# Layer-norm statistics for the later token blocks moved from VectorE to ScalarE accumulator outputs, with a deeper pool for the small tiles

A Trainium2 kernel in Tile, reviewed for correctness before it was run.

## The reference

~~~python
import numpy as np
import jax
import jax.numpy as jnp
def _softmax(x, axis=-1):
    return jax.nn.softmax(x, axis=axis)
def _gelu(x):
    return jax.nn.gelu(x, approximate=True)
def _silu(x):
    return jax.nn.silu(x)
def _sigmoid(x):
    return jax.nn.sigmoid(x)
def _layernorm(x, axis=-1, eps=1e-05):
    m = jnp.mean(x, axis=axis, keepdims=True)
    v = jnp.var(x, axis=axis, keepdims=True)
    return (x - m) / jnp.sqrt(v + eps)
def _scatter_add(tgt, idx, src, axis=0):
    return tgt.at[idx].add(src)
def _segment_sum(src, seg, n):
    return jax.ops.segment_sum(src, seg, n)
kernel_name = 'mk_prb_d1_jaxref_r8_fd708a'
def setup_inputs(seed: int=0):
    np.random.seed(seed)
    _w = jnp.asarray
    def _L0_attn_setup():
        import jax, jax.numpy as jnp
        import numpy as np
        N_HEADS = 16
        LOCAL_WINDOW = 64
        ROPE_BASE = 10000.0
        def _rotate_half(x):
            x1 = x[..., 0::2]
            x2 = x[..., 1::2]
            return jnp.stack((-x2, x1), axis=-1).reshape(x.shape)
        def _rope_cache(T, hd, dtype):
            half = hd // 2
            inv_freq = 1.0 / ROPE_BASE ** (jnp.arange(half, dtype=dtype) / half)
            t = jnp.arange(T, dtype=dtype)
            freqs = t[:, None] * inv_freq[None, :]
            cos = jnp.repeat(jnp.cos(freqs), 2, axis=-1)
            sin = jnp.repeat(jnp.sin(freqs), 2, axis=-1)
            return (cos, sin)
        key = jax.random.key(seed)
        k1, k2, k3, k4 = jax.random.split(key, 4)
        B, T, C = (2, 256, 128)
        x = jax.random.normal(k1, (B, T, C), dtype=jnp.float32)
        Wqkv = jax.random.normal(k2, (3 * C, C), dtype=jnp.float32) * 0.02
        Wproj = jax.random.normal(k3, (C, C), dtype=jnp.float32) * 0.02
        bproj = jax.random.normal(k4, (C,), dtype=jnp.float32) * 0.02
        return {'x': x, 'Wqkv': Wqkv, 'Wproj': Wproj, 'bproj': bproj}
    _L0_attn_in = _L0_attn_setup()
    def _L0_ffn_setup():
        import jax, jax.numpy as jnp
        import numpy as np
        NUM_EXPERTS = 8
        TOP_K = 2
        D = 128
        H = 4 * D
        B, S = (4, 256)
        key = jax.random.key(seed)
        ks = jax.random.split(key, 8)
        s = 0.02
        return {'x': jax.random.normal(ks[0], (B, S, D), dtype=jnp.float32), 'gate_w': jax.random.normal(ks[1], (NUM_EXPERTS, D), dtype=jnp.float32) * s, 'gate_b': jnp.zeros((NUM_EXPERTS,), dtype=jnp.float32), 'w1': jax.random.normal(ks[2], (NUM_EXPERTS, D, H), dtype=jnp.float32) * s, 'b1': jnp.zeros((NUM_EXPERTS, H), dtype=jnp.float32), 'w2': jax.random.normal(ks[3], (NUM_EXPERTS, H, D), dtype=jnp.float32) * s, 'b2': jnp.zeros((NUM_EXPERTS, D), dtype=jnp.float32)}
    _L0_ffn_in = _L0_ffn_setup()
    _d = {'L0_attn_x': _L0_attn_in['x'], 'L0_attn_Wqkv': _L0_attn_in['Wqkv'], 'L0_attn_Wproj': _L0_attn_in['Wproj'], 'L0_attn_bproj': _L0_attn_in['bproj'], 'L0_ffn_gate_w': _L0_ffn_in['gate_w'], 'L0_ffn_gate_b': _L0_ffn_in['gate_b'], 'L0_ffn_w1': _L0_ffn_in['w1'], 'L0_ffn_b1': _L0_ffn_in['b1'], 'L0_ffn_w2': _L0_ffn_in['w2'], 'L0_ffn_b2': _L0_ffn_in['b2']}
    _x0 = _d['L0_attn_x']
    _d['L0_attn_x'] = jax.random.normal(jax.random.fold_in(jax.random.key(seed), 1), (32, 256, 128), dtype=_x0.dtype)
    del _x0
    return _d
def reference(L0_attn_x, L0_attn_Wqkv, L0_attn_Wproj, L0_attn_bproj, L0_ffn_gate_w, L0_ffn_gate_b, L0_ffn_w1, L0_ffn_b1, L0_ffn_w2, L0_ffn_b2):
    def _L0_attn_ref(x, Wqkv, Wproj, bproj):
        import jax, jax.numpy as jnp
        import numpy as np
        N_HEADS = 16
        LOCAL_WINDOW = 64
        ROPE_BASE = 10000.0
        def _rotate_half(x):
            x1 = x[..., 0::2]
            x2 = x[..., 1::2]
            return jnp.stack((-x2, x1), axis=-1).reshape(x.shape)
        def _rope_cache(T, hd, dtype):
            half = hd // 2
            inv_freq = 1.0 / ROPE_BASE ** (jnp.arange(half, dtype=dtype) / half)
            t = jnp.arange(T, dtype=dtype)
            freqs = t[:, None] * inv_freq[None, :]
            cos = jnp.repeat(jnp.cos(freqs), 2, axis=-1)
            sin = jnp.repeat(jnp.sin(freqs), 2, axis=-1)
            return (cos, sin)
        B, T, C = x.shape
        H = N_HEADS
        hd = C // H
        qkv = (x @ Wqkv.T).reshape(B, T, 3, H, hd).transpose(2, 0, 3, 1, 4)
        q, k, v = (qkv[0], qkv[1], qkv[2])
        cos, sin = _rope_cache(T, hd, x.dtype)
        cos = cos[None, None]
        sin = sin[None, None]
        q = q * cos + _rotate_half(q) * sin
        k = k * cos + _rotate_half(k) * sin
        scale = 1.0 / jnp.sqrt(jnp.asarray(hd, dtype=x.dtype))
        scores = jnp.einsum('bhqd,bhkd->bhqk', q, k) * scale
        i = jnp.arange(T)[:, None]
        j = jnp.arange(T)[None, :]
        allow = (j <= i) & (jnp.abs(i - j) <= LOCAL_WINDOW)
        scores = jnp.where(allow[None, None], scores, jnp.asarray(-jnp.inf, dtype=x.dtype))
        attn = jax.nn.softmax(scores, axis=-1)
        y = jnp.einsum('bhqk,bhkd->bhqd', attn, v)
        y = y.transpose(0, 2, 1, 3).reshape(B, T, C)
        return y @ Wproj.T + bproj
    def _L0_ffn_ref(x, gate_w, gate_b, w1, b1, w2, b2):
        import jax, jax.numpy as jnp
        import numpy as np
        NUM_EXPERTS = 8
        TOP_K = 2
        D = 128
        H = 4 * D
        B, S = (4, 256)
        orig_shape = x.shape
        xf = x.reshape(-1, orig_shape[-1])
        gates = xf @ gate_w.T + gate_b
        weights, indices = jax.lax.top_k(gates, TOP_K)
        weights = jax.nn.softmax(weights, axis=-1)
        out = jnp.zeros_like(xf)
        for e in range(NUM_EXPERTS):
            w_e = jnp.sum(weights * (indices == e), axis=-1, keepdims=True)
            h = jax.nn.gelu(xf @ w1[e] + b1[e], approximate=False)
            out = out + w_e * (h @ w2[e] + b2[e])
        return out.reshape(orig_shape)
    x = L0_attn_x
    xn = _layernorm(x, axis=-1)
    x = x + _L0_attn_ref(xn, L0_attn_Wqkv, L0_attn_Wproj, L0_attn_bproj) + _L0_ffn_ref(xn, L0_ffn_gate_w, L0_ffn_gate_b, L0_ffn_w1, L0_ffn_b1, L0_ffn_w2, L0_ffn_b2)
    return x
_drawn_inputs = setup_inputs
def setup_inputs(seed=0):
    import zlib
    import numpy as np
    out = dict(_drawn_inputs(seed))
    spreads = {'L0_ffn_gate_b': (0.0, 0.1), 'L0_ffn_b1': (0.0, 0.48), 'L0_ffn_b2': (0.0, 0.1)}
    factors = {'L0_attn_Wqkv': 6.39, 'L0_attn_Wproj': 6.27, 'L0_attn_bproj': 2.773}
    for name, (base, spread) in spreads.items():
        noise = np.random.default_rng([zlib.crc32(name.encode()), seed]).standard_normal(out[name].shape)
        drawn = base * np.exp(spread * noise) if base else spread * noise
        out[name] = jnp.asarray(drawn.astype(out[name].dtype))
    for name, factor in factors.items():
        out[name] = (out[name] * factor).astype(out[name].dtype)
    return out
~~~

## The kernel before

This version passed the check below.

Parts that the change does not touch are left out, as marked.

~~~python
import math
from contextlib import ExitStack
import numpy as np
import concourse.bass as bass
import concourse.tile as tile
from concourse import mybir
from concourse.masks import make_identity
from concourse._compat import with_exitstack
F32 = mybir.dt.float32
I32 = mybir.dt.int32
BF16 = mybir.dt.bfloat16
AF = mybir.ActivationFunctionType
ALU = mybir.AluOpType
AX = mybir.AxisListType
PSUM = bass.MemoryType.PSUM
P = 128
NH = 16
HD = 8
WIN = 64
T = 256
NE = 8
EPS = 1e-5
ROPE_BASE = 10000.0
NEG = -1.0e30
TB = 512
NT = TB // P
BT = 256
NF, NHB, NHU = 57, 21, 14
NB = NF + NHB
HT = BT // 2
ER = 8192 + HT
NI = NHB - NHU
NG = 4
HB = 64
NR = HB + 12
C_COS = 0
C_SIN = 256
C_HEAD = 512
C_MQ = 516
C_MK = 772
C_PICK = 964
C_PRE = 1220
C_TIE = 1348
C_NUM = 1356
C_BASE = 1364
C_RUN = C_BASE + NE
C_BLK = C_RUN + 17 * NE
C_AT = C_BLK + NB
C_ROW = C_AT + NB
C_VOID = C_ROW + 128
C_ALL = C_VOID + 15
ROW = 130
def constants():
    f = np.float32
    c = np.zeros((P, C_ALL), f)
    p = np.arange(P)
    e = np.arange(NE)
    c[:, C_PRE : C_PRE + P] = p[:, None] < p[None, :]
    c[:, C_TIE : C_TIE + NE] = NE - e
    c[:, C_HEAD : C_HEAD + 4] = (p % 4)[:, None] == np.arange(4)[None, :]
    c[:, C_NUM : C_NUM + NE] = e
    n = np.arange(NB)
    c[:, C_BLK : C_BLK + NB] = np.where(n < NF, n, n - NF)
    c[:, C_AT : C_AT + NB] = np.where(n < NF, BT * n, HT * (n - NF - NHU) + NE * ER)
    c[:, C_ROW : C_ROW + 128] = p[:, None] + P * np.arange(128)[None, :]
    c[:, C_BASE : C_BASE + NE] = ER * e
    c[:, C_RUN : C_RUN + 17 * NE] = np.arange(17 * NE) % 17 > 0
    c[:, C_VOID : C_VOID + 15] = 2 * 8192 + HT * np.arange(15)[None, :] + p[:, None]
    r = (p % HB)[:, None]
    k = np.arange(2 * HB)[None, :]
    ok = (k >= r) & (k <= r + WIN)
    c[:, C_MQ : C_MQ + 2 * HB] = np.where(ok & (k >= HB), f(0), f(NEG))
    c[:, C_MQ + 2 * HB : C_MQ + 4 * HB] = np.where(ok, f(0), f(NEG))
    q = np.arange(HB)[None, :]
    c[:, C_MK : C_MK + HB] = np.where(q >= r, f(0), f(NEG))
    c[:, C_MK + HB : C_MK + 2 * HB] = np.where(q <= r, f(0), f(NEG))
    c[:, C_MK + 2 * HB : C_MK + 3 * HB] = NEG
    for i in range(4):
        at = C_PICK + HB * i
        c[:HB, at : at + HB] = np.eye(HB, dtype=f)
        c[HB + 3 * i : HB + 3 * i + 3, at : at + HB] = 1
    half = HD // 2
    inv = f(1.0) / f(ROPE_BASE) ** (np.arange(half, dtype=f) / f(half))
    freq = np.arange(T, dtype=f)[None, :] * inv[p % 32 // 8][:, None]
    c[:, C_COS : C_COS + T] = np.cos(freq)
    c[:, C_SIN : C_SIN + T] = np.sin(freq) * np.where(p % 8 < 4, f(-1), f(1))[:, None]
    return c, np.zeros((P, 2 * P), f)
@with_exitstack
def tile_layer(
    ctx: ExitStack,
    tc: tile.TileContext,
    x: bass.AP,
    wqkv: bass.AP,
    wproj: bass.AP,
    bproj: bass.AP,
    gate_w: bass.AP,
    gate_b: bass.AP,
    w1: bass.AP,
    b1: bass.AP,
    w2: bass.AP,
    b2: bass.AP,
    cst: bass.AP,
    zero: bass.AP,
    out: bass.AP,
):
    nc = tc.nc
    B, _, D = x.shape
    H = w1.shape[2]
    NHC = H // P
    NU = B * T // TB
    NN = NU * NT
    GN = NN // NG
    WROW = H + NHC * D + D
    xf = x.rearrange("b t d -> (b t) d")
    of = out.rearrange("b t d -> (b t) d")
    keep = ctx.enter_context(tc.tile_pool(name="keep", bufs=1))
    def kept(name, shape, dtype=F32):
        return keep.tile(shape, dtype, tag=name, name=name)
    EN = mybir.EngineType
    ctx.enter_context(
        tc.manual_schedule(engines={EN.PE, EN.DVE, EN.Activation, EN.SP, EN.Pool})
    )
    pools = ExitStack()
    def pool(name, bufs, **kw):
        return pools.enter_context(tc.tile_pool(name=name, bufs=bufs, **kw))
    fixed, work = pool("fixed", 1), pool("work", 2)
    ps_m, ps_s = pool("ps_m", 3, space=PSUM), pool("ps_s", 1, space=PSUM)
    ps_y = pool("ps_y", 1, space=PSUM)
    early = ExitStack()
    xnp = early.enter_context(tc.tile_pool(name="xnp", bufs=1))
    small = early.enter_context(tc.tile_pool(name="small", bufs=2))
    xns = [xnp.tile([P, NT, ROW], F32, tag=f"xn{u}", name=f"xn{u}") for u in range(NU)]
    raw = ExitStack()
    rawp = raw.enter_context(tc.tile_pool(name="raw", bufs=1))
    ident = kept("ident", [P, P])
    make_identity(nc, ident)
    c = kept("c", [P, C_ALL])
    wqkv_n = rawp.tile([P, 3, D], F32, tag="wqkv_n", name="wqkv_n")
    gw_n = rawp.tile([NE, D], F32, tag="gw_n", name="gw_n")
    wproj_n = rawp.tile([P, D], F32, tag="wproj_n", name="wproj_n")
    gb = kept("gb", [P, NE])
    b1_n = kept("b1_n", [NE, H])
    b2_n = rawp.tile([NE, D], F32, tag="b2_n", name="b2_n")
    bp_n = rawp.tile([NE, D], F32, tag="bp_n", name="bp_n")
    nc.scalar.dma_start(out=gw_n, in_=gate_w)
    nc.scalar.dma_start(out=gb, in_=gate_b.partition_broadcast(P))
    nc.scalar.dma_start(out=bp_n, in_=bproj.partition_broadcast(NE))
    nc.scalar.dma_start(out=b2_n, in_=b2)
    xs = [kept(f"x{u}", [P, NT, D]) for u in range(NU)]
    def load_x(u, tiles=slice(0, NT)):
        at = u * TB
        nc.sync.dma_start(
            out=xs[u][:, tiles, :],
            in_=xf[at + tiles.start * P : at + tiles.stop * P, :].rearrange(
                "(n p) d -> p n d", p=P
            ),
        )
    load_x(0, slice(0, 2))
    nc.sync.dma_start(out=wqkv_n, in_=wqkv.rearrange("(t p) c -> p t c", p=P))
    nc.sync.dma_start(out=c[:, 0:C_MQ], in_=cst[:, 0:C_MQ])
    load_x(0, slice(2, 4))
    nc.sync.dma_start(out=c[:, C_MQ:C_PICK], in_=cst[:, C_MQ:C_PICK])
    load_x(1)
    nc.sync.dma_start(out=c[:, C_PICK:C_ALL], in_=cst[:, C_PICK:C_ALL])
    nc.sync.dma_start(out=wproj_n, in_=wproj)
    load_x(2)
    def loads_late():
        for u in range(3, NU):
            yield False
            load_x(u)
            if u == 3:
                nc.sync.dma_start(out=b1_n, in_=b1)
    xs_d = tc.dram_tile([NE * ER + NI * HT, ROW], F32, name="xs_d")
    ys_d = tc.dram_tile([2 * B * T + (NE + NI) * HT, D], F32, name="ys_d")
    w_d = tc.dram_tile([NE, P, WROW], F32, name="w_d")
    b2_d = tc.dram_tile([NE, D], F32, name="b2_d")
    cos = c[:, C_COS : C_COS + T].unsqueeze(1).to_broadcast([P, 2, T])
    sin = c[:, C_SIN : C_SIN + T].unsqueeze(1).to_broadcast([P, 2, T])
    wT = kept("wT", [P, 3, D])
    gwT = kept("gwT", [P, NE])
    wpT = kept("wpT", [P, D])
    nhalf = kept("nhalf", [P, NT])
    w_all = kept("w_all", [P, NN, NE])
    goes = kept("goes", [P, 2, NN, 2], I32)
    slot = kept("slot", [P, NN, 2], I32)
    run = kept("run", [P, NE, GN + 1])
    ends = kept("ends", [1, NE], I32)
    exps = kept("exps", [1, 2, NB], I32)
    b1_b = kept("b1_b", [P, NHC, NB])
    ones = kept("ones", [P, P])
    xnT = [kept(f"xnT{u}", [P, TB]) for u in range(NU)]
    def weights(misc):
        pw = misc("pw")
        for t in range(3):
            nc.tensor.transpose(pw[:, t * D : (t + 1) * D], wqkv_n[:, t, :], ident)
        for t in (1, 0):
            natural = pw[:, t * D : (t + 1) * D].rearrange(
                "p (i s d) -> p i d s", i=4, s=4
            )
            nc.vector.tensor_copy(
                wT[:, t, :].rearrange("p (i d s) -> p i d s", i=4, d=HD), natural
            )
        nc.vector.tensor_copy(wT[:, 2, :], pw[:, 2 * D : 3 * D])
    def weights_gates(misc):
        pw2 = misc("pw2")
        nc.tensor.matmul(pw2[:, 0:NE], lhsT=gw_n, rhs=ident[0:NE, 0:NE], start=True, stop=True)
        nc.vector.tensor_copy(gwT, pw2[:, 0:NE])
    def weights_late(misc):
        pw3 = misc("pw3")
        nc.tensor.transpose(pw3[:, 0:D], wproj_n, ident)
        nc.vector.tensor_copy(wpT, pw3[:, 0:D])
        nc.vector.tensor_add(b2_n, b2_n, bp_n)
        nc.sync.dma_start(out=b2_d[:, :], in_=b2_n)
    mq = kept("mq", [P, 2, 2 * HB], BF16)
    unit = kept("unit", [P, P], BF16)
    unit2 = kept("unit2", [P, HB], BF16)
    pick_i = kept("pick_i", [NR, 4, HB], BF16)
    own, nxt, non = (slice(C_MK + HB * n, C_MK + HB * (n + 1)) for n in range(3))
    def masks():
        nc.vector.tensor_copy(
            mq, c[:, C_MQ : C_MQ + 4 * HB].rearrange("p (n k) -> p n k", n=2)
        )
        nc.vector.tensor_copy(unit2[0:HB, :], ident[0:HB, 0:HB])
        nc.vector.tensor_copy(unit2[HB:P, :], ident[HB:P, HB:P])
    def masks_late():
        nc.vector.tensor_copy(unit, ident)
        nc.vector.tensor_copy(
            pick_i, c[0:NR, C_PICK : C_PICK + 4 * HB].rearrange("p (i k) -> p i k", i=4)
        )
    def norm(u, lo=0, hi=NT):
        tiles, nt, name = slice(lo, hi), hi - lo, f"{u}_{lo}"
        st = small.tile([P, NT, 6], F32, tag="st", name=f"st{name}")
        mv = small.tile([P, NT, 2], F32, tag="mv", name=f"mv{name}")
        for n in range(nt):
            if n % 2 == 0:
                yield True
            nc.vector.bn_stats(st[:, n, :], xs[u][:, lo + n, :])
            nc.vector.bn_aggr(mv[:, n, :], st[:, n, :])
        ve = small.tile([P, NT], F32, tag="ve", name=f"ve{name}")
        nc.vector.tensor_scalar_add(ve[:, 0:nt], mv[:, 0:nt, 1], EPS)
        rstd = small.tile([P, NT], F32, tag="rstd", name=f"rstd{name}")
        att.then(
            lambda: nc.gpsimd.tensor_tensor(rstd[:, 0:nt], ve[:, 0:nt], nhalf[:, 0:nt], ALU.pow)
        )
        yield False
        off = small.tile([P, NT], F32, tag="off", name=f"off{name}")
        nc.vector.scalar_tensor_tensor(
            off[:, 0:nt], mv[:, 0:nt, 0], -1.0, rstd[:, 0:nt], ALU.mult, ALU.mult
        )
        xn = xns[u]
        for n in range(nt):
            if n == 2 and u > 1:
                yield False
            nc.scalar.activation(
                xn[:, lo + n, 0:D], xs[u][:, lo + n, :], AF.Identity,
                bias=off[:, n : n + 1], scale=rstd[:, n : n + 1],
            )
        yield False
        pt = misc(f"pt{name}")
        for n in range(nt):
            nc.tensor.transpose(pt[:, n * P : (n + 1) * P], xn[:, lo + n, 0:D], ident)
        nc.scalar.copy(xnT[u][:, lo * P : hi * P], pt[:, 0 : nt * P])
        yield False
        pg = misc(f"pg{name}")
        for n in range(nt):
            nc.tensor.matmul(
                pg[:, n * NE : (n + 1) * NE], lhsT=xnT[u][:, (lo + n) * P : (lo + n + 1) * P],
                rhs=gwT, start=True, stop=True,
            )
        nc.vector.tensor_add(
            w_all[:, u * NT + lo : u * NT + hi, :],
            pg[:, 0 : nt * NE].rearrange("p (n e) -> p n e", e=NE),
            gb.unsqueeze(1).to_broadcast([P, nt, NE]),
        )
    def route(g, rt, misc):
        tiles = slice(g * GN, (g + 1) * GN)
        def temp(name, shape, dtype=F32):
            return rt.tile(shape, dtype, tag=name, name=f"{name}_{g}")
        def wide(a):
            return a.unsqueeze(2).to_broadcast([P, GN, NE])
        def highest(w, k):
            yield True
            m = temp(f"m{k}", [P, GN])
            nc.vector.tensor_reduce(m, w, AX.X, ALU.max)
            oh = temp(f"oh{k}", [P, GN, NE])
            nc.vector.tensor_tensor(oh, w, wide(m), ALU.is_equal)
            nc.vector.tensor_mul(
                oh, oh, c[:, C_TIE : C_TIE + NE].unsqueeze(1).to_broadcast([P, GN, NE])
            )
            yield True
            t = temp("t", [P, GN])
            nc.vector.tensor_reduce(t, oh, AX.X, ALU.max)
            nc.vector.tensor_tensor(oh, oh, wide(t), ALU.is_equal)
            return m, oh
        w = w_all[:, tiles, :]
        m0, oh0 = yield from highest(w, 0)
        rest = temp("rest", [P, GN, NE])
        nc.vector.scalar_tensor_tensor(rest, oh0, NEG, w, ALU.mult, ALU.add)
        m1, oh1 = yield from highest(rest, 1)
        nc.vector.tensor_sub(m1, m1, m0)
        both = temp("both", [P, GN, NE])
        nc.vector.tensor_add(both, oh0, oh1)
        yield False
        flat = both.rearrange("p n e -> p (n e)")
        n = GN * NE
        nc.scalar.activation(m1, m1, AF.Exp)
        pre = misc(f"pre{g}")
        nc.tensor.matmul(
            pre[:, 0:n], lhsT=c[:, C_PRE : C_PRE + P], rhs=flat, start=True, stop=True
        )
        nc.tensor.matmul(pre[:, n : 2 * n], lhsT=ones, rhs=flat, start=True, stop=True)
        row = temp("row", [P, GN, NE])
        nc.scalar.copy(row, pre[:, 0:n].rearrange("p (n e) -> p n e", e=NE))
        tot = temp("tot", [P, NE, GN + 1])
        nc.scalar.copy(
            tot[:, :, 1:], pre[:, n : 2 * n].rearrange("p (n e) -> p e n", e=NE)
        )
        nc.scalar.copy(
            tot[:, :, 0], run[:, :, GN] if g else c[:, C_BASE : C_BASE + NE]
        )
        yield True
        nc.vector.tensor_tensor_scan(
            run.rearrange("p e n -> p (e n)"), c[:, C_RUN : C_RUN + NE * (GN + 1)],
            tot.rearrange("p e n -> p (e n)"), 0.0, ALU.mult, ALU.add,
        )
        nc.vector.tensor_add(row, row, run[:, :, 0:GN].rearrange("p e n -> p n e"))
        for k, oh in enumerate((oh0, oh1)):
            if k:
                yield True
            nc.vector.tensor_mul(oh, oh, row)
            with nc.allow_low_precision(reason="whole numbers"):
                nc.vector.tensor_reduce(slot[:, tiles, k], oh, AX.X, ALU.add)
        yield True
        w0, w1 = (goes[:, k, tiles, 1].bitcast(F32) for k in range(2))
        nc.vector.tensor_scalar_add(m0, m1, 1.0)
        nc.vector.reciprocal(w0, m0)
        nc.vector.tensor_mul(w1, w0, m1)
    def blocks(rt, misc):
        yield False
        def temp(name, shape, dtype=F32):
            return rt.tile(shape, dtype, tag=name, name=name)
        after, base = run[:, :, GN], c[:, C_BASE : C_BASE + NE]
        def steps_of(name, more, size):
            n_i = temp(f"{name}_i", [P, NE], I32)
            nc.vector.scalar_tensor_tensor(n_i, after, float(more), base, ALU.add, ALU.subtract)
            nc.vector.tensor_single_scalar(
                n_i, n_i, size.bit_length() - 1, ALU.arith_shift_right
            )
            n = temp(name, [P, NE])
            nc.vector.tensor_copy(n, n_i)
            return n
        nc.vector.tensor_copy(ends, after[0:1, :])
        whole, halves = steps_of("whole", 0, BT), steps_of("halves", HT - 1, HT)
        f = temp("f", [P, 6, NE])
        def bounds(n, count):
            nc.vector.tensor_tensor_scan(
                f[:, n + 1, :], ones[:, 0:NE], count, 0.0, ALU.mult, ALU.add
            )
            nc.vector.tensor_sub(f[:, n, :], f[:, n + 1, :], count)
        bounds(0, whole)
        nc.vector.scalar_tensor_tensor(
            f[:, 2, :], f[:, 0, :], -float(BT), base, ALU.mult, ALU.add
        )
        yield False
        got = temp("got", [P, 2, NE])
        nc.vector.tensor_single_scalar(got, f[:, 0:2, :], float(NF), ALU.min)
        nc.vector.tensor_sub(whole, got[:, 1, :], got[:, 0, :])
        nc.vector.scalar_tensor_tensor(halves, whole, -2.0, halves, ALU.mult, ALU.add)
        bounds(3, halves)
        nc.vector.scalar_tensor_tensor(
            f[:, 5, :], f[:, 3, :], -float(HT), base, ALU.mult, ALU.add
        )
        nc.vector.scalar_tensor_tensor(
            f[:, 5, :], whole, float(BT), f[:, 5, :], ALU.mult, ALU.add
        )
        nc.vector.tensor_scalar_add(f[:, 5, :], f[:, 5, :], -float(NE * ER - NHU * HT))
        yield False
        pf = misc("pf")
        for k in range(6):
# ... lines 380 to 389 left out
        for n, cols in sides:
            blk = c[0:NE, C_BLK + cols.start : C_BLK + cols.stop]
            nc.vector.tensor_scalar(oh[:, cols], blk, fT[:, n : n + 1], None, ALU.is_ge)
            nc.vector.scalar_tensor_tensor(
                oh[:, cols], blk, fT[:, n + 1 : n + 2], oh[:, cols], ALU.is_lt, ALU.mult
            )
        yield False
        pn = misc("pn")
        nc.tensor.matmul(pn[0:1, 0:NB], lhsT=fT[:, 6:7], rhs=oh, start=True, stop=True)
# ... lines 399 to 411 left out
        nc.scalar.copy(b1_b.rearrange("p k b -> p (k b)"), pb[:, 0 : NHC * NB])
        yield False
        nc.vector.tensor_copy(exps[:, 0, :], nums[:, 0, :])
        nc.vector.tensor_add(exps[:, 1, :], c[0:1, C_AT : C_AT + NB], nums[:, 1, :])
    spread, returned = [], []
    gap = kept("gap", [1, 1])
    def numbers(u, k):
        nc.gpsimd.tensor_copy(
            xns[u][:, :, D:].bitcast(I32), goes[:, k, u * NT : (u + 1) * NT, :]
        )
    def spread_tile(n, k):
        spread.append(
            nc.gpsimd.indirect_dma_start(
                out=xs_d,
                out_offset=bass.IndirectOffsetOnAxis(ap=slot[:, n, k : k + 1], axis=0),
                in_=xns[n // NT][:, n % NT, :],
                in_offset=None,
            )
# ... lines 430 to 436 left out
    class Attention:
# ... lines 438 to 455 left out
        def clear(self, n):
            fixed = self.fixed
            def put(a, value):
                if n == 0:
                    nc.gpsimd.memset(a, value)
                else:
                    some = ident[:, 0:1].to_broadcast(a.shape)
                    nc.scalar.activation(a, some, AF.Identity, bias=value, scale=0.0)
            vst = fixed.tile([P, 3, 4, 2, 32], F32, tag=f"vst{n}", name=f"vst{n}")
            put(vst.rearrange("p n i o k -> p (n i o k)"), 1.0)
            self.vsts.append(vst)
            if n > 0:
                km = fixed.tile([P, 4, HB + T], F32, tag=f"km{n}", name=f"km{n}")
                put(km.rearrange("p s t -> p (s t)"), 0.0)
                self.kms.append(km)
            qm = fixed.tile([P, 4, T], F32, tag=f"qm{n}", name=f"qm{n}")
            put(qm.rearrange("p s t -> p (s t)"), 0.0)
            self.qms.append(qm)
        def masks(self, n):
            yield False
            fixed = self.fixed
            pair = []
            self.rss.append(pair)
            for o, kinds in enumerate(((own, nxt, own, nxt), (non, own, nxt, own))):
                rs = fixed.tile([NR, 4, T], BF16, tag=f"rs{n}{o}", name=f"rs{n}{o}")
# ... lines 481 to 485 left out
                pair.append(rs)
                yield False
        def misc(self, name, dtype=F32):
            return self.ps_m.tile(
                [P, 2048 // mybir.dt.size(dtype)], dtype, tag="misc", name=name
            )
        def project(self, u, t, halves=slice(0, 2), alone=False):
# ... lines 493 to 496 left out
            if (u, t) not in self.half:
                self.half[u, t] = [
                    self.work.tile(
                        [P, 2, T], F32, tag=("qT", "kT")[t], name=f"r{name}", bufs=2 + t
                    ),
                    self.work.tile([P, 2, T], F32, tag="rot", name=f"rot{name}"),
# ... lines 503 to 507 left out
            if alone:
                nc.vector.tensor_mul(rb, rb, sin[:, halves, :])
            else:
                self.then(lambda: nc.gpsimd.tensor_mul(rb, rb, sin[:, halves, :]))
            nc.vector.tensor_mul(
# ... lines 513 to 526 left out
        def alone_first(self):
            a = self.qk[0, 1][:, 0, :]
            for s in range(4):
                nc.scalar.activation(
                    self.kms[0][:, s, HB:], a, AF.Identity,
                    scale=c[:, C_HEAD + s : C_HEAD + s + 1],
                )
# ... lines 534 to 568 left out
        def high(self, z, m, ip):
            q, km = self.qk[z // 2, 0][:, z % 2, :], self.kms[z % 3]
            ps = self.ps_s.tile([P, 2, 4, P], F32, tag="sh", name=f"sh{z}_{m}{ip}")
            def masks():
                for ii in range(2):
                    half = slice(HB * ii, HB * ii + HB)
                    for h in range(2):
                        which = 0 if m == 0 and h == 0 else 1
                        nc.tensor.matmul(
                            ps[HB * h : HB * h + HB, ii, :, :],
                            lhsT=unit2[half, :],
                            rhs=mq[half, which, :].unsqueeze(1).to_broadcast([HB, 4, 2 * HB]),
                            start=True, stop=False, skip_group_check=True,
                        )
            def scores():
                for h in range(2):
                    t = 2 * m + h
                    for ii in range(2):
                        r = slice(32 * (2 * ip + ii), 32 * (2 * ip + ii) + 32)
                        nc.tensor.matmul(
                            ps[HB * h : HB * h + HB, ii, :, :],
                            lhsT=q[r, t * HB : (t + 1) * HB],
                            rhs=km[r, :, t * HB : (t + 2) * HB],
                            start=False, stop=True, skip_group_check=True,
                        )
                        yield
            def drain():
                if (m, ip) == (0, 0):
                    self.seqs[z] = dict(
                        mx=self.work.tile([P, 2, 4, 4], F32, tag="mx", name=f"mx{z}")
# ... lines 599 to 603 left out
        def parts(self, z):
            mx = self.seqs[z]["mx"]
            pc = self.work.tile([P, 2, 4, 4, 3], BF16, tag="pc", name=f"pc{z}")
            at = [pc[:, :, :, :, n].rearrange("p m s i -> p m i s") for n in range(3)]
            rest = self.work.tile([P, 2, 4, 4], F32, tag="rest", name=f"rest{z}")
# ... lines 609 to 613 left out
            self.past.append(pc[0:1, 0, 0, 0, 2:3])
        def parts_rows(self, z, both=False):
            pc = self.seqs[z]["pc"]
            pm = self.misc(f"pm{z}", BF16)
# ... lines 618 to 623 left out
            for n, rs in enumerate(self.rss[z % 2]):
                (nc.vector.tensor_copy if both and n else nc.scalar.copy)(
                    rs[HB:NR, :, :], pm[HB:NR, :].rearrange("p (s t) -> p s t", s=4)
                )
        def less(self, z, n, ip, tag="sl"):
            k, qm, rs = self.qk[z // 2, 1][:, z % 2, :], self.qms[z % 3], self.rss[z % 2]
            ps = self.ps_s.tile([P, 2, 4, P], F32, tag=tag, name=f"sl{z}_{n}{ip}")
            def masks():
                for ii in range(2):
                    for e in range(2):
                        nc.tensor.matmul(
                            ps[HB * e : HB * e + HB, ii, :, :],
                            lhsT=pick_i[:, 2 * ip + ii, :],
                            rhs=rs[e][:, :, n * P : (n + 1) * P],
                            start=True, stop=False, skip_group_check=True,
                        )
            def scores():
                does = ((0, 0, 0, P), (1, 1, HB, P)) if n == 0 else (
                    (0, 2, 0, P), (1, 1, 0, HB), (1, 3, HB, P))
                for e, kt, lo, hi in does:
                    for ii in range(2):
                        r = slice(32 * (2 * ip + ii), 32 * (2 * ip + ii) + 32)
                        nc.tensor.matmul(
                            ps[HB * e : HB * e + HB, ii, :, lo:hi],
                            lhsT=k[r, kt * HB : (kt + 1) * HB],
                            rhs=qm[r, :, n * P + lo : n * P + hi],
                            start=False, stop=True, skip_group_check=True,
                        )
                        yield
            def drain():
                pr = self.work.tile([P, 2, 4, P], F32, tag="pr", name=f"pr{z}_{n}{ip}", bufs=3)
# ... lines 655 to 657 left out
        def values(self, z, n):
            q = self.seqs[z]
            py = self.ps_y.tile([P, 4, P], F32, tag="y", name=f"y{z}_{n}")
            for tile_, lo, hi in ((0, 0, P),) if n == 0 else ((2, 0, HB), (1, HB, P)):
                for o in range(2):
                    for i in range(4):
                        nc.tensor.matmul(
                            py[32 * i : 32 * i + 32, 2 * o : 2 * o + 2, lo:hi],
                            lhsT=self.vsts[z % 3][:, tile_, i, o, :],
                            rhs=q["pr", n, i // 2][:, i % 2, 2 * o : 2 * o + 2, lo:hi],
                            start=True, stop=True, skip_group_check=True,
                        )
            if n == 0:
                q["yt"] = self.work.tile([P, 4, 8, 32], F32, tag="yt", name=f"yt{z}", bufs=1)
# ... lines 672 to 676 left out
        def divide(self, z):
# ... lines 678 to 684 left out
            rc = self.work.tile([P, 4, 8], F32, tag="rc", name=f"rc{z}")
            nc.vector.reciprocal(rc, view(30, [(248, 4), (32, 8)]))
            yn = self.work.tile([P, 8, 4, HD], F32, tag="yn", name=f"yn{z}", bufs=1)
# ... lines 688 to 692 left out
            yT = self.work.tile([P, T], F32, tag="yT", name=f"yT{z}")
# ... lines 694 to 696 left out
        def end(self, z):
            u, b, yT = z // 2, z % 2, self.seqs.pop(z)["yT"]
            po = self.misc(f"pj{z}")
            for n in range(2):
# ... lines 701 to 703 left out
                )
            xb = xs[u][:, 2 * b : 2 * b + 2, :]
            nc.vector.tensor_add(xb, po[:, 0 : 2 * D].rearrange("p (n d) -> p n d", d=D), xb)
            self.past.append(xb[0:1, 0, 0:1])
            self.ended.add(z)
            if u in self.added:
                self.out(z)
        def out(self, z):
            u, b = z // 2, z % 2
            nc.sync.dma_start(
                out=of[z * T : (z + 1) * T, :].rearrange("(n p) d -> p n d", p=P),
                in_=xs[u][:, 2 * b : 2 * b + 2, :],
            )
        def run(self, beside):
# ... lines 718 to 735 left out
            for z in range(first, stop):
                for r in range(4):
                    lz, ln = (z - 2, 1) if r < 2 else (z - 1, 0)
                    together(
                        self.less(lz, ln, 1 - r % 2) if live(lz) else None,
                        self.high(z, r // 2, r % 2),
                    )
                    if z < first + 3:
                        self.warm(4 if z == first else 3 if (z, r) < (first + 1, 2) else 2)
                    u = z // 2 + 1
                    more = u in us
                    if r == (z == 1) and z % 2 and more:
                        self.sum(u, 1)
                    if r == 0:
                        if live(z - 2):
                            self.values(z - 2, 0)
                        if live(z - 1):
                            self.parts_rows(z - 1)
                    if z == 1 and r == 0:
                        self.project(u, 1)
                    if r == 1 and z and more:
                        self.project(u, 1 - z % 2)
                    if r == 1 and live(z + 1):
                        self.alone(z + 1, 1)
                    if r == 2:
# ... lines 761 to 764 left out
                    if r == 3:
                        if z % 2 and more:
                            self.sum(u, 0)
                        self.parts(z)
# ... lines 769 to 772 left out
            def single(z, n, ip):
                masks, scores, drain = self.less(z, n, ip, "sl" if ip else "sh")
                masks()
                for _ in scores():
# ... lines 777 to 802 left out
    att.kms.append(fixed.tile([P, 4, HB + T], F32, tag="km0", name="km0"))
# ... lines 804 to 856 left out
    def experts():
        with (
            tc.tile_pool(name="wt", bufs=5) as wt,
            tc.tile_pool(name="hid", bufs=2) as hid,
            tc.tile_pool(name="io", bufs=2) as io,
        ):
            def load(b):
                e = nc.sync.value_load(exps[0:1, 0, b : b + 1], min_val=0, max_val=NE - 1)
                n = 2 if b < NF else 1
                end = NE * ER - HT if b < NF else NE * ER + NI * HT
                r = nc.sync.value_load(
                    exps[0:1, 1, b : b + 1], min_val=0, max_val=end - n * P
                )
                x = wt.tile([P, 2, ROW], F32, tag="xg", name=f"xg{b}")[:, 0:n]
# ... lines 871 to 873 left out
                w = wt.tile([P, WROW], F32, tag="w", name=f"w{b}")
# ... lines 875 to 878 left out
            def turn(b, x):
# ... lines 880 to 883 left out
                xT = io.tile([P, BT], F32, tag="xT", name=f"xgT{b}")[:, 0 : n * P]
                nc.vector.tensor_copy(xT, pt)
                at = io.tile([P, 2, 2], I32, tag="at", name=f"at{b}", bufs=4)[:, 0:n]
                nc.vector.tensor_copy(at, x[:, :, D:].bitcast(I32))
                return xT, at
            def up(b, xT, w):
                t = xT.shape[1]
                h = hid.tile([P, NHC, BT], F32, tag="h", name=f"h{b}")[:, :, 0:t]
                for k, tag in ((0, "sh"), (2, "sl")):
                    ph = ps_s.tile([P, 2, 4, P], F32, tag=tag, name=f"ph{b}_{k}").rearrange(
# ... lines 894 to 901 left out
                    for j in range(2):
                        nc.scalar.activation(
                            h[:, k + j, :], ph[:, j * BT : j * BT + t], AF.Gelu,
                            bias=b1_b[:, k + j, b : b + 1],
                        )
                return h
            def down(b, h, w, at):
                m = at.shape[1]
                z = w[:, H : H + NHC * D].rearrange("p (k d) -> p k d", d=D)
                po = ps_y.tile([P, 4, P], F32, tag="y", name=f"po{b}").rearrange(
# ... lines 912 to 919 left out
                y = io.tile([P, 2, D], F32, tag="y", name=f"yg{b}", bufs=4)[:, 0:m]
# ... lines 921 to 959 left out
    def collect():
        for k in range(2):
            for u in range(NU):
                yield
                at = k * B * T + u * TB
                nc.gpsimd.dma_start(
                    out=xs[u], in_=ys_d[at : at + TB, :].rearrange("(n p) d -> p n d", p=P),
                    accum_op=ALU.add,
                )
                if k:
                    att.added.add(u)
                    for z in (2 * u, 2 * u + 1):
                        if z in att.ended:
                            att.out(z)
    def beside():
        yield from opening()
        rt = early.enter_context(tc.tile_pool(name="rt", bufs=1))
        void = rt.tile([P, NE, ROW], F32, tag="void", name="void")
# ... lines 978 to 981 left out
        def pack():
            for e in range(NE):
                yield False
                nc.sync.dma_start(out=w_d[e, :, 0:H], in_=w1[e])
                nc.sync.dma_start(
                    out=w_d[e, :, H : H + NHC * D].rearrange("p (k d) -> p k d", d=D),
                    in_=w2[e].rearrange("(k p) d -> p k d", p=P),
                )
                yield False
                nc.sync.dma_start(
                    out=w_d[e, :, H + NHC * D :], in_=b2_d[e : e + 1, :].to_broadcast([P, D])
                )
        def fills():
            yield False
            fill(0, NE)
            for e in range(NE):
# ... lines 998 to 1005 left out
                if e % 2:
                    yield False
        slots = []
        def scatters():
            for g in range(NG):
                while g not in slots:
                    yield
                for n in range(2 * GN):
                    k, tile_ = n // GN, g * GN + n % GN
                    if n % NT == 0:
                        numbers(tile_ // NT, k)
                    nc.gpsimd.tensor_copy(gap, att.past[0] if n % 2 == 0 else att.past[-1])
                    spread_tile(tile_, k)
                    if n % 2:
                        yield
        going = [["norm1", second, False]]
        finished = {"norm0"}
        def begin(name, steps, urgent=False):
            entry = [name, steps, next(steps)]
            going.insert(0, entry) if urgent else going.append(entry)
        def go_on(entry):
            entry[2] = next(entry[1], None)
            if entry[2] is None:
                finished.add(entry[0])
                going.remove(entry)
        rows = NE * ER
# ... lines 1032 to 1038 left out
        transfers = scatters()
        u, g, last = 2, 0, False
        while next(transfers, transfers) is not transfers:
            z, r = att.now
# ... lines 1043 to 1046 left out
            if (z, r) == (3, 0):
                begin("pack", pack())
            room = ((2, 2, 0, 0) if z == 0 else (1, 1, 0, 1) if z % 2 else (2, 1, 0, 1))[r]
            light = [e for e in going if e[2] is False]
            for entry in light:
                go_on(entry)
            while room > 0:
                due = [e for e in going if e[2] is True and e not in light]
                if due:
                    go_on(due[0])
                elif u < NU:
                    begin(f"norm{u}", norm(u))
                    u += 1
                    continue
                else:
                    break
                room -= 1
            if g < NG and all(f"norm{n}" in finished for n in range(NU // NG * (g + 1))):
                begin(f"route{g}", route(g, rt, misc), urgent=True)
                g += 1
            slots.extend(n for n in range(NG) if f"route{n}" in finished and n not in slots)
            if len(slots) == NG and not last:
                begin("blocks", blocks(rt, misc))
                last = True
            if "blocks" in finished and "fills" not in [e[0] for e in going] + list(finished):
                begin("fills", fills())
            yield
        assert not going, going
        apart(spread, "spread")
        early.close()
        yield from experts()
        apart(returned, "returned")
# ... lines 1079 to 1081 left out
_INS = [
# ... lines 1083 to 1085 left out
_OUTS = [((32, 256, 128), "float32")]
def kernel(**inputs):
    import concourse.bacc as _bacc
    import concourse.tile as _tile
    from concourse.bass_utils import run_bass_kernel_spmd as _run
    nc = _bacc.Bacc("TRN2", target_bir_lowering=False, num_devices=1)
    arrays, args = {}, []
    given = {name: np.ascontiguousarray(inputs[name]) for name in _INS}
    given["const_cols"], given["const_experts"] = constants()
    for name, a in given.items():
        arrays[f"in_{name}_dram"] = a
        args.append(
            nc.dram_tensor(
# ... lines 1099 to 1101 left out
    for i, (shape, dtype) in enumerate(_OUTS):
        dt = mybir.dt.from_np(np.dtype(dtype))
        args.append(nc.dram_tensor(f"out_{i}_dram", shape, dt, kind="ExternalOutput").ap())
# ... lines 1105 to 1109 left out
~~~

## The change

The kernel takes load off VectorE by computing the layer-norm mean and variance of blocks 4 to 15 on ScalarE. An Identity pass with `accum_out` gives the row sum, VectorE turns it into the negative mean, and a Square pass with that as bias accumulates the centred sum of squares. The destination `xn` serves as scratch for both passes before the final normalisation overwrites it. The work is cut into more interleaved steps, so the `small` pool grows from two to four buffers.

~~~diff
--- before.py
+++ after.py
@@ -127,9 +127,9 @@
     ps_m, ps_s = pool("ps_m", 3, space=PSUM), pool("ps_s", 1, space=PSUM)
     ps_y = pool("ps_y", 1, space=PSUM)
     early = ExitStack()
     xnp = early.enter_context(tc.tile_pool(name="xnp", bufs=1))
-    small = early.enter_context(tc.tile_pool(name="small", bufs=2))
+    small = early.enter_context(tc.tile_pool(name="small", bufs=4))
     xns = [xnp.tile([P, NT, ROW], F32, tag=f"xn{u}", name=f"xn{u}") for u in range(NU)]
     raw = ExitStack()
     rawp = raw.enter_context(tc.tile_pool(name="raw", bufs=1))
     ident = kept("ident", [P, P])
@@ -228,30 +228,46 @@
             pick_i, c[0:NR, C_PICK : C_PICK + 4 * HB].rearrange("p (i k) -> p i k", i=4)
         )
     def norm(u, lo=0, hi=NT):
         tiles, nt, name = slice(lo, hi), hi - lo, f"{u}_{lo}"
-        st = small.tile([P, NT, 6], F32, tag="st", name=f"st{name}")
         mv = small.tile([P, NT, 2], F32, tag="mv", name=f"mv{name}")
-        for n in range(nt):
-            if n % 2 == 0:
-                yield True
-            nc.vector.bn_stats(st[:, n, :], xs[u][:, lo + n, :])
-            nc.vector.bn_aggr(mv[:, n, :], st[:, n, :])
         ve = small.tile([P, NT], F32, tag="ve", name=f"ve{name}")
-        nc.vector.tensor_scalar_add(ve[:, 0:nt], mv[:, 0:nt, 1], EPS)
+        if u < 4:
+            st = small.tile([P, NT, 6], F32, tag="st", name=f"st{name}")
+            for n in range(nt):
+                if n % 2 == 0:
+                    yield True
+                nc.vector.bn_stats(st[:, n, :], xs[u][:, lo + n, :])
+                nc.vector.bn_aggr(mv[:, n, :], st[:, n, :])
+            nc.vector.tensor_scalar_add(ve[:, 0:nt], mv[:, 0:nt, 1], EPS)
+        else:
+            xn = xns[u]
+            for n in range(nt):
+                if n % 2 == 0:
+                    yield True
+                nc.scalar.activation(
+                    xn[:, n, 0:D], xs[u][:, n, :], AF.Identity, accum_out=mv[:, n, 0:1]
+                )
+            nc.vector.tensor_scalar_mul(mv[:, :, 0], mv[:, :, 0], -1.0 / D)
+            for n in range(nt):
+                if n % 2 == 0:
+                    yield False
+                nc.scalar.activation(
+                    xn[:, n, 0:D], xs[u][:, n, :], AF.Square, bias=mv[:, n, 0:1],
+                    accum_out=mv[:, n, 1:2],
+                )
+            nc.vector.tensor_scalar(ve, mv[:, :, 1], 1.0 / D, EPS, ALU.mult, ALU.add)
         rstd = small.tile([P, NT], F32, tag="rstd", name=f"rstd{name}")
         att.then(
             lambda: nc.gpsimd.tensor_tensor(rstd[:, 0:nt], ve[:, 0:nt], nhalf[:, 0:nt], ALU.pow)
         )
         yield False
         off = small.tile([P, NT], F32, tag="off", name=f"off{name}")
         nc.vector.scalar_tensor_tensor(
-            off[:, 0:nt], mv[:, 0:nt, 0], -1.0, rstd[:, 0:nt], ALU.mult, ALU.mult
+            off[:, 0:nt], mv[:, 0:nt, 0], -1.0 if u < 4 else 1.0, rstd[:, 0:nt], ALU.mult, ALU.mult
         )
         xn = xns[u]
         for n in range(nt):
-            if n == 2 and u > 1:
-                yield False
             nc.scalar.activation(
                 xn[:, lo + n, 0:D], xs[u][:, lo + n, :], AF.Identity,
                 bias=off[:, n : n + 1], scale=rstd[:, n : n + 1],
             )
~~~

## The check

The check is the build for the chip, then a run in the instruction-level simulator with its race detector on. The run must end, and the outputs must be finite and agree with the reference within bounds. The ways it can end:

A. it passes
B. a data race: two accesses to the same memory (SBUF, PSUM or DRAM) that nothing orders, a PSUM bank conflict among them
C. a semaphore race: a wait that different increments can meet, or an increment or clear that is not ordered with a wait and can change what the wait sees
D. deadlock or hang: instructions wait on each other for ever, whether the build finds the cycle, the simulator stops, or the run times out
E. NaN or inf turns up in an output or on the way
F. wrong values: finite, but they differ from the reference by more than the check allows
G. a read of memory that was never written or still holds another tile's data, or an access out of bounds
H. the build refuses the kernel: no space, an operand or instruction that the hardware rules do not allow, or a check of the builder such as low-precision accumulation
I. the chip stops the program with an error

## The review, before the run

**Arithmetic.** The Identity pass leaves the row sum in `mv[:, n, 0]`. `tensor_scalar_mul(mv[:, :, 0], mv[:, :, 0], -1.0 / D)` makes it −mean. Square with `bias=mv[:, n, 0:1]` sums (x−mean)², and `tensor_scalar(ve, mv[:, :, 1], 1.0 / D, EPS, ALU.mult, ALU.add)` gives var+eps. `off` must be −mean·rstd. The sign factor is 1.0 for `u >= 4`, where `mv` is already negative, and −1.0 otherwise, so both branches agree. The variance is two-pass in fp32, with no cancellation. The Trainium skill, "ScalarE: Activation LUTs", gives the function as func(scale·in + bias) with an optional accumulator output, and lists square in the 1-ULP class.

**Routing sensitivity.** A changed rounding of `xn` could flip a near-tied top-2 choice. The perturbation is about 1e-7, similar to the difference from the reference already present, so the added risk is small.

**Uninitialised reads.** Each `accum_out` column is written before it is read. All four columns 0 are written before the multiply, and all four columns 1 before `ve`. The new branch runs only for full blocks from `norm(u)`, so using `n` without `lo` and the full `ve` is correct. An `accum_out` that added to old memory would read memory that was never written or still holds another tile's data. The skill describes an engine accumulator written out, not an add to the destination.

**Scratch in `xn`.** Each `xns[u]` has its own tag with one buffer. Identity, Square and the final Identity all run on ScalarE, in order. The transposes are traced afterwards. `numbers` touches only columns `D:`, and scatters need the route finished, which needs the norms finished.

**Cross-engine order.** ScalarE sum, VectorE multiply, ScalarE Square, VectorE `ve`, GpSimd pow, VectorE `off`, ScalarE: every link goes through `mv`, `ve`, `rstd` or `off`, all tracked tiles. Each consumer is traced after its producer, so these links alone cannot close a cycle in the manual order.

**Slots.** `begin` starts a norm only when nothing is due, so at most one norm sits between its two `yield True` steps. Once False, a norm advances every round: Square 0–1, Square 2–3 with `ve`, then `off`. `mv` therefore stays live for three rounds after the second True step. The densest window has rooms 1, 2, 1: A ends, B takes both steps, C starts. That is three live `mv` tiles against four buffers. Two would not have been enough. An urgent route can hold one norm mid-way (norm5 waits from round 11 to round 16), but nothing starts behind it.

**Progress.** Norms 2 and 3 lose a light round and later ones gain one; the room spent per norm is still two. By count, norm4 ends near z=3, while `project(4)` comes near z=6. Route0's last step still lands in round 21, because its four True steps end in round 16 and the light step runs in round 17.

**PSUM.** `pt` and `pg` are each filled and drained inside one step, as before.

**Space.** Per partition, `st` is 96 bytes and the other four tags at most 32 each, so two more buffers add 448 bytes. Summing the visible tiles with `rt` gives about 209 KB of about 212,800 bytes. That is tight but fits.

**Least trusted place.** `att.then(...)` defers the pow, and its body is not shown. Before, for `u > 1`, it was queued only in a room step, never at r=2, where room is 0. Now it is queued in a light step and can land at r=2: norm5 gets there in round 18 and reads `rstd` in round 19. If the queue were not emptied in that round, `off` would be traced before `rstd` is written. The same mechanism serves `project` at r=1 with `sum` at r=3, and a queue emptied every round is the natural reading. The omitted lines do not prove it.

Chances: A 0.83, B 0.02, C 0.01, D 0.03, E 0.01, F 0.03, G 0.04, H 0.03, I 0.00.

Forecast: A

## The result

The version passed the check. It also gave the right result on a Trainium2 chip.

## An earlier try

An earlier version of this change read memory that it had not written, or went out of bounds:

~~~text
RuntimeError: Attempt to read data for sbuf tensor xnT2_162 (id: 61) accessed memory that's uninitialized
~~~

From that version to this one:

~~~diff
--- before.py
+++ after.py
@@ -225,19 +225,19 @@
     def masks_late():
         nc.vector.tensor_copy(unit, ident)
         nc.vector.tensor_copy(
             pick_i, c[0:NR, C_PICK : C_PICK + 4 * HB].rearrange("p (i k) -> p i k", i=4)
         )
     def norm(u, lo=0, hi=NT):
         tiles, nt, name = slice(lo, hi), hi - lo, f"{u}_{lo}"
         mv = small.tile([P, NT, 2], F32, tag="mv", name=f"mv{name}")
         ve = small.tile([P, NT], F32, tag="ve", name=f"ve{name}")
-        if u < 2:
+        if u < 4:
             st = small.tile([P, NT, 6], F32, tag="st", name=f"st{name}")
             for n in range(nt):
                 if n % 2 == 0:
                     yield True
                 nc.vector.bn_stats(st[:, n, :], xs[u][:, lo + n, :])
                 nc.vector.bn_aggr(mv[:, n, :], st[:, n, :])
             nc.vector.tensor_scalar_add(ve[:, 0:nt], mv[:, 0:nt, 1], EPS)
         else:
             xn = xns[u]
@@ -257,19 +257,19 @@
                 )
             nc.vector.tensor_scalar(ve, mv[:, :, 1], 1.0 / D, EPS, ALU.mult, ALU.add)
         rstd = small.tile([P, NT], F32, tag="rstd", name=f"rstd{name}")
         att.then(
             lambda: nc.gpsimd.tensor_tensor(rstd[:, 0:nt], ve[:, 0:nt], nhalf[:, 0:nt], ALU.pow)
         )
         yield False
         off = small.tile([P, NT], F32, tag="off", name=f"off{name}")
         nc.vector.scalar_tensor_tensor(
-            off[:, 0:nt], mv[:, 0:nt, 0], -1.0 if u < 2 else 1.0, rstd[:, 0:nt], ALU.mult, ALU.mult
+            off[:, 0:nt], mv[:, 0:nt, 0], -1.0 if u < 4 else 1.0, rstd[:, 0:nt], ALU.mult, ALU.mult
         )
         xn = xns[u]
         for n in range(nt):
             nc.scalar.activation(
                 xn[:, lo + n, 0:D], xs[u][:, lo + n, :], AF.Identity,
                 bias=off[:, n : n + 1], scale=rstd[:, n : n + 1],
             )
         yield False
         pt = misc(f"pt{name}")
~~~

## Which parts matter

Each of these was run through the same check:

- the change without its part at lines 131 to 131 (from `small = early.enter_context(tc.tile_pool(name="small", bufs=2))`) of the kernel before: passed the check
- the change without its part at lines 232 to 240 (from `st = small.tile([P, NT, 6], F32, tag="st", name=f"st{name}")`) of the kernel before: gave wrong values ("output 0 (32, 256, 128): relative error 2.387e-01 (under 2e-2 is asked for); farthest at (20, 7, 20): 4.40640926361084 for -0.2716686427593231")
- the change without its part at lines 248 to 248 (from `off[:, 0:nt], mv[:, 0:nt, 0], -1.0, rstd[:, 0:nt], ALU.mult, ALU.mult`) of the kernel before: gave wrong values ("output 0 (32, 256, 128): relative error 2.387e-01 (under 2e-2 is asked for); farthest at (20, 7, 20): 4.406408786773682 for -0.2716686427593231")

## Why

**Trace order is what the earlier try decides.** Tile's dependency tracking orders a reader behind a writer when the writer is traced first. Steps of `norm` are traced one by one beside the attention rounds, so the number of yields fixes when `xnT[u]` is written.

Count resumes after the second `yield True`:

- In the old code for `u > 1`, the copy `nc.scalar.copy(xnT[u]...` came in the fourth resume: statistics and pow, two normalised tiles, two more, then transposes.
- In the new ScalarE branch it comes in the fifth: Identity and scaling, Square 0–1, Square 2–3 with pow, `off` with normalisation, then transposes.
- In the kept `bn_stats` branch it comes in the third, because the change also drops `if n == 2 and u > 1:`.

The earlier try used `if u < 2:` and so put blocks 2 and 3 on the five-resume branch too. The simulator stopped at a read of `xnT2_162` that was uninitialised. Moving both thresholds to 4 was the only difference shown, and it cleared the error.

Block 2 therefore could not afford the longer branch, and blocks 4 to 15 can. For `u = 4` the printed call `self.project(u, 1 - z % 2)` first comes at z = 6, r = 1, since `u = z // 2 + 1`. The printed call gives `self.project(2, 1)` for block 2 first at z = 2, r = 1; the body of `project` is not printed, so trace order as the cause is an inference from the counts above and from the threshold that cleared the error. Whether block 3 alone could use the new branch was not run.

**The sign of the mean.** The new branch stores −mean through `tensor_scalar_mul(mv[:, :, 0], mv[:, :, 0], -1.0 / D)`, and `off` must then use 1.0. Two runs with a part left out broke this pairing:

- Without the statistics part, `mv` holds +mean and the factor is 1.0.
- Without the `off` part, `mv` holds −mean and the factor is −1.0.

Both make `off` equal +mean·rstd. Both gave relative error 2.387e-01, farthest at (20, 7, 20). Sequence 20 is block 10, so it lies on the new branch. Reading the sign as the shared cause is inference from the code, but the matching errors support it strongly.

**Statistics.** Each `accum_out` column is written before VectorE reads it: all four sums before the scaling, all four squares before `ve`. The results matched the reference, so the accumulator output did not pick up old contents.

**Scratch.** Identity, Square and the last Identity all write `xn[:, n, 0:D]` from ScalarE, each block has its own tag, and the transposes are traced after all three. The race detector found nothing.

**Deferred pow.** `att.then(...)` takes the pow as a function and, by its name, may trace it later than the step of `norm` that hands it over. Had it been traced after `off`, `rstd` would have been read unwritten, as `xnT2` was. The pass shows that this does not happen; the body of `then` is not printed.

**Pool depth.** `bufs=4` is not what makes the version pass. With that part left out, and so with two buffers, the check also passed. Either three `mv` tiles are never live together, or the third tile's first write waits for a release that does arrive. The run does not say which. Whether four buffers make it faster was not run.

No run restored the dropped `yield False` on its own, so its separate effect on blocks 2 and 3 is not settled.

## On a chip

The Trainium skill's page "ScalarE: Activation LUTs" says results come from piecewise-cubic tables generated to an error budget (1 ULP for identity and square), and that a function missing from the active set gives wrong values without a fault, which the compiler back end normally prevents by placing the table load. A simulator pass does not by itself show that the chip's tables agree closely enough to keep near-tied expert choices; here the chip run gave the right result.

## The review in hindsight

The forecast was right. What carried it was the Progress paragraph, which compared when a block's norm ends with when `project` for it is traced, and the step "The sign factor is 1.0 for `u >= 4`, where `mv` is already negative", which two of the runs with a part left out confirm.

This statement was wrong: "Two would not have been enough." The run with two buffers passed. The review counted three live `mv` tiles and assumed that this count is reached, and that reaching it must break the kernel. It did not ask whether the third tile's first write could simply wait for a release that does not depend on it. By the printed steps, once Square 2–3 of a block is traced, only VectorE and GpSimd work remains before `off` makes the last read of its `mv`. That at least allows a plain wait; other work of those two engines in between is partly left out.

The review named the deferred pow as the least trusted place. The earlier try points to a tight margin in when `xnT2` is written. The Progress paragraph noted that norms 2 and 3 lose a light round, but not that the threshold of 4 is what keeps block 2 off the longer branch.

## What to carry to other kernels

When work is traced by interleaved generators, an extra yield can move every later write of that generator back in trace order. Count the steps to each shared tile's write and compare with the first traced reader, above all for the first blocks, which can have the least slack. When a helper value changes sign or scale in one branch, check each consumer's factor against that branch. More live tiles than slots is not by itself a deadlock: look for a cycle before saying that a buffer count is required.
